# Fused cross-attention, self-attention and expert kernel: hand-written synchronisation revised across the output projection, the attention unit ring, the score splitting and the expert loop

A Trainium2 kernel in raw Bass, reviewed for correctness before it was run.

## The reference

~~~python
import numpy as np
import jax
import jax.numpy as jnp
def _softmax(x, axis=-1):
    return jax.nn.softmax(x, axis=axis)
def _gelu(x):
    return jax.nn.gelu(x, approximate=True)
def _silu(x):
    return jax.nn.silu(x)
def _sigmoid(x):
    return jax.nn.sigmoid(x)
def _layernorm(x, axis=-1, eps=1e-05):
    m = jnp.mean(x, axis=axis, keepdims=True)
    v = jnp.var(x, axis=axis, keepdims=True)
    return (x - m) / jnp.sqrt(v + eps)
def _scatter_add(tgt, idx, src, axis=0):
    return tgt.at[idx].add(src)
def _segment_sum(src, seg, n):
    return jax.ops.segment_sum(src, seg, n)
kernel_name = 'mk_xattn_ffn_d2_seqx_r4_1fb8e3'
def setup_inputs(seed: int=0):
    np.random.seed(seed)
    _w = jnp.asarray
    def _rec_inputs():
        import jax
        import jax.numpy as jnp
        _rk = jax.random.key(seed)
        x = 7.22e-05 + 1 * jax.random.normal(jax.random.fold_in(_rk, 1), (2, 1024, 256), jnp.float32)
        _lenS = 1024 - jax.random.randint(jax.random.fold_in(_rk, 7), (2,), 0, max(1, 1024 // 4) + 1, jnp.int32)
        _lenS2 = 64 - jax.random.randint(jax.random.fold_in(_rk, 8), (2,), 0, max(1, 64 // 4) + 1, jnp.int32)
        _ctx_1024P = jax.random.normal(jax.random.fold_in(_rk, 11), (2, 16, 256), jnp.float32)
        _ctx_1024c = jax.random.dirichlet(jax.random.fold_in(_rk, 511), 0.3 * jnp.ones((16,), jnp.float32), (2, 64))
        _ctx_1024t = jnp.einsum('bsk,bkd->bsd', _ctx_1024c, _ctx_1024P)
        _ctx_1024t = _ctx_1024t * jax.lax.rsqrt(jnp.mean(jnp.square(_ctx_1024t)) + 1e-12) * 0.953939
        ctx_1024 = 4.13588e-05 + 0.999923 * (_ctx_1024t + 0.3 * jax.random.normal(jax.random.fold_in(_rk, 611), (2, 64, 256), jnp.float32))
        return (x, ctx_1024)
    x, ctx_1024 = _rec_inputs()
    def _L0_xattn_setup():
        import jax, jax.numpy as jnp
        import numpy as np
        D_MODEL = 256
        NUM_HEADS = 16
        D_K = D_MODEL // NUM_HEADS
        B, S = (4, 512)
        key = jax.random.key(seed)
        ks = jax.random.split(key, 11)
        scale = 1.0 / np.sqrt(D_MODEL)
        inp = {'query': jax.random.normal(ks[0], (B, S, D_MODEL), dtype=jnp.float32), 'key': jax.random.normal(ks[1], (B, S, D_MODEL), dtype=jnp.float32), 'value': jax.random.normal(ks[2], (B, S, D_MODEL), dtype=jnp.float32), 'Wq': jax.random.normal(ks[3], (D_MODEL, D_MODEL), dtype=jnp.float32) * scale, 'bq': jnp.zeros((D_MODEL,), dtype=jnp.float32), 'Wk': jax.random.normal(ks[4], (D_MODEL, D_MODEL), dtype=jnp.float32) * scale, 'bk': jnp.zeros((D_MODEL,), dtype=jnp.float32), 'Wv': jax.random.normal(ks[5], (D_MODEL, D_MODEL), dtype=jnp.float32) * scale, 'bv': jnp.zeros((D_MODEL,), dtype=jnp.float32), 'Wo': jax.random.normal(ks[6], (D_MODEL, D_MODEL), dtype=jnp.float32) * scale, 'bo': jnp.zeros((D_MODEL,), dtype=jnp.float32)}
        return inp
    _L0_xattn_all = _L0_xattn_setup()
    _L0_xattn_in = {k: v for k, v in _L0_xattn_all.items() if k in ('Wq', 'bq', 'Wk', 'bk', 'Wv', 'bv', 'Wo', 'bo')}
    del _L0_xattn_all
    def _L0_ffn_setup():
        import jax, jax.numpy as jnp
        import numpy as np
        DIM, HEADS, FFN, E = (256, 16, 1024, 8)
        B, S = (2, 256)
        EPS = 1e-05
        def _ln(x, g, b):
            mu = jnp.mean(x, axis=-1, keepdims=True)
            var = jnp.mean((x - mu) ** 2, axis=-1, keepdims=True)
            return (x - mu) * jax.lax.rsqrt(var + EPS) * g + b
        key = jax.random.key(seed)
        ks = jax.random.split(key, 20)
        sd = 0.02
        d, f = (DIM, FFN)
        return {'x': jax.random.normal(ks[0], (B, S, d), jnp.float32), 'ln1_g': jnp.ones((d,), jnp.float32), 'ln1_b': jnp.zeros((d,), jnp.float32), 'Wqkv': jax.random.normal(ks[1], (d, 3 * d), jnp.float32) * sd, 'bqkv': jnp.zeros((3 * d,), jnp.float32), 'Wo': jax.random.normal(ks[2], (d, d), jnp.float32) * sd, 'bo': jnp.zeros((d,), jnp.float32), 'ln2_g': jnp.ones((d,), jnp.float32), 'ln2_b': jnp.zeros((d,), jnp.float32), 'gate_w': jax.random.normal(ks[3], (d, E), jnp.float32) * sd, 'W1': jax.random.normal(ks[4], (E, d, f), jnp.float32) * sd, 'b1': jnp.zeros((E, f), jnp.float32), 'W2': jax.random.normal(ks[5], (E, f, d), jnp.float32) * sd, 'b2': jnp.zeros((E, d), jnp.float32), 'rW1': jax.random.normal(ks[6], (d, f), jnp.float32) * sd, 'rb1': jnp.zeros((f,), jnp.float32), 'rW2': jax.random.normal(ks[7], (f, d), jnp.float32) * sd, 'rb2': jnp.zeros((d,), jnp.float32), 'coef_w': jax.random.normal(ks[8], (d, 2), jnp.float32) * sd, 'coef_b': jnp.zeros((2,), jnp.float32)}
    _L0_ffn_all = _L0_ffn_setup()
    _L0_ffn_in = {k: v for k, v in _L0_ffn_all.items() if k in ('ln1_g', 'ln1_b', 'Wqkv', 'bqkv', 'Wo', 'bo', 'ln2_g', 'ln2_b', 'gate_w', 'W1', 'b1', 'W2', 'b2', 'rW1', 'rb1', 'rW2', 'rb2', 'coef_w', 'coef_b')}
    del _L0_ffn_all
    def _L1_xattn_setup():
        import jax, jax.numpy as jnp
        import numpy as np
        D_MODEL = 256
        NUM_HEADS = 16
        HEAD_DIM = D_MODEL // NUM_HEADS
        key = jax.random.key(seed)
        ks = jax.random.split(key, 10)
        B, SQ, SKV = (4, 512, 512)
        s = 1.0 / np.sqrt(D_MODEL)
        return {'query': jax.random.normal(ks[0], (B, SQ, D_MODEL), jnp.float32), 'key_value': jax.random.normal(ks[1], (B, SKV, D_MODEL), jnp.float32), 'Wq': jax.random.normal(ks[2], (D_MODEL, D_MODEL), jnp.float32) * s, 'bq': jnp.zeros((D_MODEL,), jnp.float32), 'Wk': jax.random.normal(ks[3], (D_MODEL, D_MODEL), jnp.float32) * s, 'bk': jnp.zeros((D_MODEL,), jnp.float32), 'Wv': jax.random.normal(ks[4], (D_MODEL, D_MODEL), jnp.float32) * s, 'bv': jnp.zeros((D_MODEL,), jnp.float32), 'Wo': jax.random.normal(ks[5], (D_MODEL, D_MODEL), jnp.float32) * s, 'bo': jnp.zeros((D_MODEL,), jnp.float32)}
    _L1_xattn_all = _L1_xattn_setup()
    _L1_xattn_in = {k: v for k, v in _L1_xattn_all.items() if k in ('Wq', 'bq', 'Wk', 'bk', 'Wv', 'bv', 'Wo', 'bo')}
    del _L1_xattn_all
    def _L1_ffn_setup():
        import jax, jax.numpy as jnp
        import numpy as np
        B, S, D, F, E = (4, 512, 256, 1024, 4)
        key = jax.random.key(seed)
        ks = jax.random.split(key, 8)
        sd = 1.0 / np.sqrt(D)
        sf = 1.0 / np.sqrt(F)
        return {'x': jax.random.normal(ks[0], (B, S, D), dtype=jnp.float32), 'W1': jax.random.uniform(ks[1], (E, D, F), jnp.float32, -sd, sd), 'b1': jax.random.uniform(ks[2], (E, F), jnp.float32, -sd, sd), 'W2': jax.random.uniform(ks[3], (E, F, D), jnp.float32, -sf, sf), 'b2': jax.random.uniform(ks[4], (E, D), jnp.float32, -sf, sf), 'Wu': jax.random.uniform(ks[5], (D, 1), jnp.float32, -sd, sd), 'bu': jax.random.uniform(ks[6], (1,), jnp.float32, -sd, sd)}
    _L1_ffn_all = _L1_ffn_setup()
    _L1_ffn_in = {k: v for k, v in _L1_ffn_all.items() if k in ('W1', 'b1', 'W2', 'b2', 'Wu', 'bu')}
    del _L1_ffn_all
    return {'x': x, 'ctx_1024': ctx_1024, 'L0_xattn_Wq': _L0_xattn_in['Wq'], 'L0_xattn_bq': _L0_xattn_in['bq'], 'L0_xattn_Wk': _L0_xattn_in['Wk'], 'L0_xattn_bk': _L0_xattn_in['bk'], 'L0_xattn_Wv': _L0_xattn_in['Wv'], 'L0_xattn_bv': _L0_xattn_in['bv'], 'L0_xattn_Wo': _L0_xattn_in['Wo'], 'L0_xattn_bo': _L0_xattn_in['bo'], 'L0_ffn_ln1_g': _L0_ffn_in['ln1_g'], 'L0_ffn_ln1_b': _L0_ffn_in['ln1_b'], 'L0_ffn_Wqkv': _L0_ffn_in['Wqkv'], 'L0_ffn_bqkv': _L0_ffn_in['bqkv'], 'L0_ffn_Wo': _L0_ffn_in['Wo'], 'L0_ffn_bo': _L0_ffn_in['bo'], 'L0_ffn_ln2_g': _L0_ffn_in['ln2_g'], 'L0_ffn_ln2_b': _L0_ffn_in['ln2_b'], 'L0_ffn_gate_w': _L0_ffn_in['gate_w'], 'L0_ffn_W1': _L0_ffn_in['W1'], 'L0_ffn_b1': _L0_ffn_in['b1'], 'L0_ffn_W2': _L0_ffn_in['W2'], 'L0_ffn_b2': _L0_ffn_in['b2'], 'L0_ffn_rW1': _L0_ffn_in['rW1'], 'L0_ffn_rb1': _L0_ffn_in['rb1'], 'L0_ffn_rW2': _L0_ffn_in['rW2'], 'L0_ffn_rb2': _L0_ffn_in['rb2'], 'L0_ffn_coef_w': _L0_ffn_in['coef_w'], 'L0_ffn_coef_b': _L0_ffn_in['coef_b'], 'L1_xattn_Wq': _L1_xattn_in['Wq'], 'L1_xattn_bq': _L1_xattn_in['bq'], 'L1_xattn_Wk': _L1_xattn_in['Wk'], 'L1_xattn_bk': _L1_xattn_in['bk'], 'L1_xattn_Wv': _L1_xattn_in['Wv'], 'L1_xattn_bv': _L1_xattn_in['bv'], 'L1_xattn_Wo': _L1_xattn_in['Wo'], 'L1_xattn_bo': _L1_xattn_in['bo'], 'L1_ffn_W1': _L1_ffn_in['W1'], 'L1_ffn_b1': _L1_ffn_in['b1'], 'L1_ffn_W2': _L1_ffn_in['W2'], 'L1_ffn_b2': _L1_ffn_in['b2'], 'L1_ffn_Wu': _L1_ffn_in['Wu'], 'L1_ffn_bu': _L1_ffn_in['bu']}
def reference(x, ctx_1024, L0_xattn_Wq, L0_xattn_bq, L0_xattn_Wk, L0_xattn_bk, L0_xattn_Wv, L0_xattn_bv, L0_xattn_Wo, L0_xattn_bo, L0_ffn_ln1_g, L0_ffn_ln1_b, L0_ffn_Wqkv, L0_ffn_bqkv, L0_ffn_Wo, L0_ffn_bo, L0_ffn_ln2_g, L0_ffn_ln2_b, L0_ffn_gate_w, L0_ffn_W1, L0_ffn_b1, L0_ffn_W2, L0_ffn_b2, L0_ffn_rW1, L0_ffn_rb1, L0_ffn_rW2, L0_ffn_rb2, L0_ffn_coef_w, L0_ffn_coef_b, L1_xattn_Wq, L1_xattn_bq, L1_xattn_Wk, L1_xattn_bk, L1_xattn_Wv, L1_xattn_bv, L1_xattn_Wo, L1_xattn_bo, L1_ffn_W1, L1_ffn_b1, L1_ffn_W2, L1_ffn_b2, L1_ffn_Wu, L1_ffn_bu):
    import jax
    import jax.numpy as jnp
    def _L0_xattn_ref(query, key, value, Wq, bq, Wk, bk, Wv, bv, Wo, bo):
        import jax, jax.numpy as jnp
        import numpy as np
        D_MODEL = 256
        NUM_HEADS = 16
        D_K = D_MODEL // NUM_HEADS
        B, S = (4, 512)
        b, sq, _ = query.shape
        sk = key.shape[1]
        Q = query @ Wq + bq
        K = key @ Wk + bk
        V = value @ Wv + bv
        Q = Q.reshape(b, sq, NUM_HEADS, D_K).transpose(0, 2, 1, 3)
        K = K.reshape(b, sk, NUM_HEADS, D_K).transpose(0, 2, 1, 3)
        V = V.reshape(b, sk, NUM_HEADS, D_K).transpose(0, 2, 1, 3)
        scores = jnp.einsum('bhqd,bhkd->bhqk', Q, K) / jnp.sqrt(jnp.float32(D_K))
        attn = jax.nn.softmax(scores, axis=-1)
        out = jnp.einsum('bhqk,bhkd->bhqd', attn, V)
        out = out.transpose(0, 2, 1, 3).reshape(b, sq, D_MODEL)
        return out @ Wo + bo
    def _L0_ffn_ref(x, ln1_g, ln1_b, Wqkv, bqkv, Wo, bo, ln2_g, ln2_b, gate_w, W1, b1, W2, b2, rW1, rb1, rW2, rb2, coef_w, coef_b):
        import jax, jax.numpy as jnp
        import numpy as np
        DIM, HEADS, FFN, E = (256, 16, 1024, 8)
        B, S = (2, 256)
        EPS = 1e-05
        def _ln(x, g, b):
            mu = jnp.mean(x, axis=-1, keepdims=True)
            var = jnp.mean((x - mu) ** 2, axis=-1, keepdims=True)
            return (x - mu) * jax.lax.rsqrt(var + EPS) * g + b
        b, s, d = x.shape
        h, dh = (HEADS, d // HEADS)
        xn = _ln(x, ln1_g, ln1_b)
        qkv = xn @ Wqkv + bqkv
        q, k, v = jnp.split(qkv, 3, axis=-1)
        q = q.reshape(b, s, h, dh)
        k = k.reshape(b, s, h, dh)
        v = v.reshape(b, s, h, dh)
        scores = jnp.einsum('bqhd,bkhd->bhqk', q, k) / jnp.sqrt(jnp.float32(dh))
        attn = jax.nn.softmax(scores, axis=-1)
        ctx = jnp.einsum('bhqk,bkhd->bqhd', attn, v).reshape(b, s, d)
        x = x + ctx @ Wo + bo
        xn2 = _ln(x, ln2_g, ln2_b)
        xt = xn2.reshape(b * s, d)
        probs = jax.nn.softmax(xt @ gate_w, axis=-1)
        gate_val = jnp.max(probs, axis=-1, keepdims=True)
        expert_idx = jnp.argmax(probs, axis=-1)
        oh = jax.nn.one_hot(expert_idx, E, dtype=xt.dtype)
        xe = jnp.einsum('te,td->etd', oh, xt)
        he = jax.nn.gelu(jnp.einsum('etd,edf->etf', xe, W1) + b1[:, None, :], approximate=False)
        ye = jnp.einsum('etf,efd->etd', he, W2) + b2[:, None, :]
        moe_out = jnp.einsum('te,etd->td', oh, ye) * gate_val
        rm = jax.nn.gelu(xt @ rW1 + rb1, approximate=False) @ rW2 + rb2
        coef = jax.nn.softmax(xt @ coef_w + coef_b, axis=-1)
        ff = moe_out * coef[:, 0:1] + rm * coef[:, 1:2]
        return x + ff.reshape(b, s, d)
    def _L1_xattn_ref(query, key_value, Wq, bq, Wk, bk, Wv, bv, Wo, bo):
        import jax, jax.numpy as jnp
        import numpy as np
        D_MODEL = 256
        NUM_HEADS = 16
        HEAD_DIM = D_MODEL // NUM_HEADS
        B, SQ, _ = query.shape
        SKV = key_value.shape[1]
        H, Dh = (NUM_HEADS, HEAD_DIM)
        Q = (query @ Wq.T + bq).reshape(B, SQ, H, Dh).transpose(0, 2, 1, 3)
        K = (key_value @ Wk.T + bk).reshape(B, SKV, H, Dh).transpose(0, 2, 1, 3)
        V = (key_value @ Wv.T + bv).reshape(B, SKV, H, Dh).transpose(0, 2, 1, 3)
        scale = jnp.asarray(np.sqrt(Dh), query.dtype)
        scores = jnp.einsum('bhqd,bhkd->bhqk', Q, K) / scale
        weights = jax.nn.softmax(scores, axis=-1)
        attn = jnp.einsum('bhqk,bhkd->bhqd', weights, V)
        attn = attn.transpose(0, 2, 1, 3).reshape(B, SQ, H * Dh)
        return attn @ Wo.T + bo
    def _L1_ffn_ref(x, W1, b1, W2, b2, Wu, bu):
        import jax, jax.numpy as jnp
        import numpy as np
        B, S, D, F, E = (4, 512, 256, 1024, 4)
        n_exp = W1.shape[0]
        seq = x.shape[1]
        u = jax.nn.sigmoid(jnp.einsum('bsd,do->bso', x, Wu) + bu)[..., 0]
        k = jnp.clip(jnp.ceil(u * n_exp), 1, n_exp).astype(jnp.int32)
        h = jax.nn.relu(jnp.einsum('bsd,edf->bsef', x, W1) + b1)
        y = jnp.einsum('bsef,efd->bsed', h, W2) + b2
        s_idx = jnp.arange(seq)
        out = jnp.zeros_like(x)
        for i in range(1, n_exp + 1):
            e_idx = (s_idx + i - 1) % n_exp
            y_i = jnp.take_along_axis(y, e_idx[None, :, None, None], axis=2)[:, :, 0, :]
            w = jnp.where(k >= i, u / i, 0.0)
            out = out + w[..., None] * y_i
        return out
    x = x + _L0_xattn_ref(_layernorm(x, axis=-1), ctx_1024, ctx_1024, L0_xattn_Wq, L0_xattn_bq, L0_xattn_Wk, L0_xattn_bk, L0_xattn_Wv, L0_xattn_bv, L0_xattn_Wo, L0_xattn_bo)
    x = x + _L0_ffn_ref(_layernorm(x, axis=-1), L0_ffn_ln1_g, L0_ffn_ln1_b, L0_ffn_Wqkv, L0_ffn_bqkv, L0_ffn_Wo, L0_ffn_bo, L0_ffn_ln2_g, L0_ffn_ln2_b, L0_ffn_gate_w, L0_ffn_W1, L0_ffn_b1, L0_ffn_W2, L0_ffn_b2, L0_ffn_rW1, L0_ffn_rb1, L0_ffn_rW2, L0_ffn_rb2, L0_ffn_coef_w, L0_ffn_coef_b)
    x = x + _L1_xattn_ref(_layernorm(x, axis=-1), ctx_1024, L1_xattn_Wq, L1_xattn_bq, L1_xattn_Wk, L1_xattn_bk, L1_xattn_Wv, L1_xattn_bv, L1_xattn_Wo, L1_xattn_bo)
    x = x + _L1_ffn_ref(_layernorm(x, axis=-1), L1_ffn_W1, L1_ffn_b1, L1_ffn_W2, L1_ffn_b2, L1_ffn_Wu, L1_ffn_bu)
    return x
_drawn_inputs = setup_inputs
def setup_inputs(seed=0):
    import zlib
    import numpy as np
    out = dict(_drawn_inputs(seed))
    spreads = {'L0_xattn_bq': (0.0, 0.393),
     'L0_xattn_bk': (0.0, 2.0),
     'L0_xattn_bv': (0.0, 0.1),
     'L0_xattn_bo': (0.0, 0.1),
     'L0_ffn_ln1_g': (1.0, 0.6),
     'L0_ffn_ln1_b': (0.0, 0.8),
     'L0_ffn_bqkv': (0.0, 0.502),
     'L0_ffn_bo': (0.0, 0.1),
     'L0_ffn_ln2_g': (1.0, 0.6),
     'L0_ffn_ln2_b': (0.0, 0.8),
     'L0_ffn_b1': (0.0, 0.8),
     'L0_ffn_b2': (0.0, 0.8),
     'L0_ffn_rb1': (0.0, 2.0),
     'L0_ffn_rb2': (0.0, 2.0),
     'L0_ffn_coef_b': (0.0, 0.8),
     'L1_xattn_bq': (0.0, 2.0),
     'L1_xattn_bk': (0.0, 2.0),
     'L1_xattn_bv': (0.0, 0.8),
     'L1_xattn_bo': (0.0, 0.8)}
    factors = {'L0_ffn_Wqkv': 2.856,
     'L0_ffn_gate_w': 8.0,
     'L0_ffn_W1': 8.0,
     'L0_ffn_W2': 8.0,
     'L0_ffn_coef_w': 7.351,
     'L1_ffn_b1': 64.0,
     'L1_ffn_b2': 54.524,
     'L0_ffn_rW1': 6.674,
     'L0_ffn_rW2': 3.714,
     'L1_ffn_W1': 4.705,
     'L1_ffn_W2': 3.556,
     'L1_ffn_Wu': 8.0}
    for name, (base, spread) in spreads.items():
        noise = np.random.default_rng([zlib.crc32(name.encode()), seed]).standard_normal(out[name].shape)
        drawn = base * np.exp(spread * noise) if base else spread * noise
        out[name] = jnp.asarray(drawn.astype(out[name].dtype))
    for name, factor in factors.items():
        out[name] = (out[name] * factor).astype(out[name].dtype)
    return out
~~~

## The kernel before

This version failed with a data race:

~~~text
PsumBankConflict: PSUM bank conflict (core 0): DVE READ(PS) and the earlier PE WRITE(PS) both use PSUM bank 6, partitions 0-31, and nothing orders them: the earlier instruction is PE instruction #120 and engine DVE is only synchronized with PE instructions through #118. Two engines may not access one 2048-byte PSUM bank within the same 32-partition quadrant at the same time, reads included and whether or not their bytes overlap (here partitions 0-127 on PE and 0-127 on DVE): the bank is one single-ported RAM per partition and the hardware does not arbitrate. On trn2 the NEFF runs to completion and NRT reports TRAINIUM_NC_ERROR_TYPE_PSUM_COLLISION (NRT_EXEC_COMPLETED_WITH_ERR, code 1004), a colliding read can return corrupted data and a colliding Activation or DVE write is mostly dropped; measured for every pairing of a PE write, an Activation read or write and a DVE read or write in one block, clean across quadrants and across banks. Order the two with a semaphore wait, or put them on different banks. (neuron-cc's scheduler fences such pairs, in a pass concourse does not run; Tile serializes the accesses to each PSUM bank.)
Prior Instruction I-764 :  PE Matmult out=[dt.float32@PS_set+3328:[[4096, 128], [1, 256]]] in=[dt.float32@arena_set+34176:[[35456, 128], [1, 256]], dt.float32@arena_set+20400:[[35456, 128], [1, 128]]] start_tensor_calc=False stop_tensor_calc=True tile_size=(128, 128) tile_position=(0, 0)  update:S[x0_wo_ready]++1
[cut]
~~~

Parts that the change does not touch are left out, as marked.

~~~python
from contextlib import ExitStack
import concourse.bass as bass
from concourse import mybir
ALU = mybir.AluOpType
ACT = mybir.ActivationFunctionType
F32 = mybir.dt.float32
BF16 = mybir.dt.bfloat16
AX_X = mybir.AxisListType.X
P = 128
B, S, D = 2, 1024, 256
T = B * S
NT = T // P
NBLK = T // 512
KD = D // P
H, DH = 16, 16
CTX = 64
FF = 1024
KF = FF // P
E0, E0R, E1 = 8, 9, 4
EPS = 1e-5
SCALE = 0.25
NG = H // 4
NU = B * NG
QT = S // P
NSTK = 3
ARENA = 35456
PAR_O = 20
H_FREE = 4
QPART = (0, 0, 1, 0, 2, 1)
KPART = (0, 1, 0, 2, 0, 1)
KS = 16 * len(QPART)
KM = KS + 3
# ... lines 33 to 41 left out
class XSems:
    NAMES = ("k_psum", "k_ready", "kbd_ready", "v_psum", "v_biased", "vbd_ready", "q_psum",
             "q_ready", "s_ready", "max_ready", "s_shifted", "p_ready", "pt_psum", "pt_act", "pt_dve",
             "av_ready", "recip_ready", "at_ready", "wo_ready", "x_biased", "x_done")
    def __init__(self, sem, n):
        for name in self.NAMES:
            self.__dict__[name] = sem(f"x{n}_{name}")
class FSems:
    NAMES = ("weights0", "weights1", "h_psum", "h_done", "o_psum", "o_free", "ct_psum", "ct_ready",
# ... lines 51 to 54 left out
def block_kernel(nc, A, out):
    ctx = ExitStack()
    with ctx:
        def sb(name, shape, dt=F32):
            return ctx.enter_context(nc.sbuf_tensor(name, shape, dt))
        def sem(name):
            return ctx.enter_context(nc.semaphore(name))
# ... lines 62 to 97 left out
        AR = sb("arena", [P, ARENA])
# ... lines 99 to 121 left out
        split = [at(3 * KD * T // 2, BF16).rearrange("p (a k t) -> p a k t", a=3, k=KD) for _ in range(2)]
        stk = [at(4 * S // 2, BF16).rearrange("p (h t) -> p h t", h=4) for _ in range(2 * NSTK)]
        qstk, kstk = stk[:NSTK], stk[NSTK:]
        vones = at(NT * H // 2 * 48).rearrange("p (t h c) -> p t h c", t=NT, c=48)
        ptb = at(2 * S).rearrange("p (n q) -> p n q", n=2)
# ... lines 127 to 137 left out
        w2 = at(2 * KF * D).rearrange("p (n k d) -> p n k d", n=2, k=KF)
        hT = at(2 * KF * 512).rearrange("p (n k t) -> p n k t", n=2, k=KF)
        cT = at(T)
        rt = [at(NT * E0) for _ in range(8)]
        assert off[0] <= ARENA - 12 * D
        def v_and_ones(t, h):
            return vones[:, t, h // 2, 16 * (h % 2):16 * (h % 2) + 32]
        PS = ctx.enter_context(nc.psum_tensor("PS", [P, 8, 512], F32))
        load = sem("load")
        load2 = sem("load2")
        wload = sem("wload")
        const = sem("const")
        ctx_turned = sem("ctx_turned")
        ctx_ready = sem("ctx_ready")
        LN = [LNSems(sem, n) for n in range(5)]
        X = [XSems(sem, n) for n in range(2)]
        F = [FSems(sem, n) for n in range(2)]
        qk_psum = sem("qk_psum")
        high_ready = sem("high_ready")
        rest_ready = sem("rest_ready")
        mid_ready = sem("mid_ready")
        low_ready = sem("low_ready")
        vs_psum = sem("vs_psum")
        vs_ready = sem("vs_ready")
        ones_ready = sem("ones_ready")
        stacked = [sem(f"stacked{n}") for n in range(NSTK)]
        unit_used = sem("unit_used")
        ring_full = sem("ring_full")
        ring_free = sem("ring_free")
        max_joined = sem("max_joined")
        msplit_ready = sem("msplit_ready")
        msplit_tmp = sem("msplit_tmp")
        mrow_landed = sem("mrow_landed")
        st_full = sem("st_full")
        exp_done = sem("exp_done")
        av_done = sem("av_done")
        o_full = sem("o_full")
        o_copied = sem("o_copied")
        rsum_ready = sem("rsum_ready")
        y_biased = sem("y_biased")
        a_turned = sem("a_turned")
        a_ready = sem("a_ready")
        so_psum = sem("so_psum")
        y_ready = sem("y_ready")
        x2_ready = sem("x2_ready")
        x_joined = sem("x_joined")
        r_psum = sem("r_psum")
        r_step = sem("r_step")
        r_exp = sem("r_exp")
        r_step1 = sem("r_step1")
        r_exp1 = sem("r_exp1")
        c_ready = [sem("c_ready0"), sem("c_ready1")]
        out_stored = sem("out_stored")
        NLOAD = [0]
        def jobs_after(u):
            return 65 * (min(u, NU - 2) + 2) + 2 * (u + 1)
        JOBS = jobs_after(NU - 1)
# ... lines 195 to 198 left out
        def _(sp):
            def ld(dst, src):
                sp.dma_start(dst, src).then_inc(load, 16)
                NLOAD[0] += 16
            ld(x[:, :, :], A["x"].rearrange("(t p) d -> p t d", p=P))
            ld(ident[:, :], A["ident"])
            ld(ctxm[:, :], A["ctx"])
            ld(cols[:, 0:10, :], A["cols"])
            ld(rows[:, :, :], A["rows"].unsqueeze(0).broadcast_to([P, 6, D]))
            ld(head_mask[:, :], A["head_mask"])
            ld(pair_mask[:, :], A["pair_mask"])
            for tile, name in ((wq, "Wq0"), (wk, "Wk0"), (wv, "Wv0"), (wo, "Wo0")):
                ld(tile, w_of(name))
            assert NLOAD[0] == 16 * 11
            n2 = 0
            for tile, name in ((w_qkv, "Wqkv"), (w_self_o, "WoS"), (w_route, "w_route")):
                sp.dma_start(tile[:, :, :], w_of(name)).then_inc(load2, 16)
                n2 += 16
            for dst, src in ((w_u[:, :, 0], A["w_u"]), (coef_b[:, :], A["coef_b"].unsqueeze(0).broadcast_to([P, 2])),
                             (bu[:, :], A["bu"].unsqueeze(0).broadcast_to([P, 1])),
                             (b1_0[:, :, :], A["b1_0"]), (b1_1[:, :, :], A["b1_1"]),
                             (b2_0[:, :], A["b2_0"]), (b2_1[:, :], A["b2_1"]),
                             (step_inv[:, :], A["step_inv"]), (step_thr[:, :], A["step_thr"]),
                             (first8[:, :], A["first8"])):
                sp.dma_start(dst, src).then_inc(load2, 16)
                n2 += 16
            assert n2 == 16 * 13
            def stack_unit(u):
                b, g = divmod(u, NG)
                if u >= NSTK:
                    sp.wait_ge(unit_used, u - NSTK + 1)
                for parts, which, dst in ((QPART, 0, qstk), (KPART, 1, kstk)):
                    for i, part in enumerate(parts):
                        for j in range(4):
                            row = (g % 2) * 64 + 16 * j
                            sp.dma_start(dst[u % NSTK][16 * i:16 * i + 16, j, :],
                                         split[which][row:row + 16, part, g // 2, b * S:(b + 1) * S])\
                                .then_inc(stacked[u % NSTK], 16)
            sp.wait_ge(high_ready, 2 * KD * NBLK)
            sp.wait_ge(mid_ready, 2 * KD * NBLK)
            sp.wait_ge(low_ready, 2 * KD * NBLK)
            for u in range(NSTK - 1):
                stack_unit(u)
            for u in range(NU):
                sp.wait_ge(msplit_ready, 2 * (u + 1))
                for i in range(3):
                    sp.dma_start(qstk[u % NSTK][KS + i:KS + i + 1, :, :].rearrange("p h t -> p (h t)"),
                                 msplit[0:32, i, :]).then_inc(mrow_landed, 16)
                if u + NSTK - 1 < NU:
                    stack_unit(u + NSTK - 1)
            def experts(n, a1, a2, count):
                f = F[n]
                def one(e, par):
                    sp.wait_ge(f.o_psum, PAR_O + NT * (e - 1))
                    sp.dma_start(w1[:, par, :, :], a1[bass.ds(e, 1)].rearrange("a (k p) f -> p (a k) f", p=P))\
                        .then_inc((f.weights0, f.weights1)[par], 16)
                    sp.dma_start(w2[:, par, :, :], a2[bass.ds(e, 1)].rearrange("a (k p) f -> p (a k) f", p=P))\
                        .then_inc((f.weights0, f.weights1)[par], 16)
                with sp.Fori(0, count // 2) as pair:
                    one(pair * 2, 0)
                    one(pair * 2 + 1, 1)
                if count % 2:
                    one(count - 1, 0)
            sp.wait_ge(ring_free, JOBS)
            experts(0, A["W1_0"], A["W2_0"], E0R)
            sp.wait_ge(F[0].o_free, PAR_O + NT * E0R)
            for tile, name in ((wq, "Wq1"), (wk, "Wk1"), (wv, "Wv1"), (wo, "Wo1")):
                sp.dma_start(tile, w_of(name)).then_inc(wload, 16)
            sp.wait_ge(X[1].x_done, NT)
            experts(1, A["W1_1"], A["W2_1"], E1)
            sp.wait_ge(F[1].o_free, PAR_O + NT * E1)
            sp.dma_start(out.rearrange("(t p) d -> p t d", p=P), x[:, :, :]).then_inc(out_stored, 16)
            sp.wait_ge(out_stored, 16)
        @block.tensor
        def _(pe):
# ... lines 274 to 284 left out
            def cross(n):
# ... lines 286 to 328 left out
                    for h in range(8):
                        last = nc.tensor.transpose(PS[:, 4 + h // 4, (h % 4) * P:(h % 4 + 1) * P],
                                                   pbuf[:, t % 3, h * P:(h + 1) * P], ident[:, :])
                    last.then_inc(s.pt_psum, 1)
                def weigh(blk):
                    b = blk // (NBLK // B)
                    pe.wait_ge(s.pt_act, 4 * blk + 4)
                    pe.wait_ge(s.pt_dve, 4 * blk + 4)
                    for m in range(KD):
                        if m:
                            pe.wait_ge(s.at_ready, KD * blk + m)
                        elif blk:
                            pe.wait_ge(s.x_done, 4 * blk)
                        for j in range(4):
                            mm(PS[32 * j:32 * j + 32, 6, :], vbd[:, b, 4 * m + j, :], pT[:, blk % 2, 4 * m + j, :],
                               start=True, stop=True)
                        for j in range(4):
                            last = mm(PS[32 * j:32 * j + 32, 7, :], pair_mask[:, :], pT[:, blk % 2, 4 * m + j, :],
                                      start=True, stop=True)
                        last.then_inc(s.av_ready, 1)
                    pe.wait_ge(s.at_ready, KD * (blk + 1))
                    for sub in range(4):
                        for m in range(KD):
                            last = mm(PS[:, 6 + sub // 2, (sub % 2) * D:(sub % 2 + 1) * D],
                                      aT[:, blk % 2, m, sub * P:(sub + 1) * P], wo[:, m, :],
                                      start=(m == 0), stop=(m == KD - 1))
                        last.then_inc(s.wo_ready, 1)
                scores(0)
                for t in range(NT):
                    if t + 1 < NT:
                        scores(t + 1)
                    turn_p(t)
                    if t % 4 == 3:
                        weigh(t // 4)
            def self_attention():
                pe.wait_ge(load2, 16 * 13)
                pe.wait_ge(X[0].x_done, NT)
                for w in range(2):
                    for m in range(KD):
                        for blk in range(NBLK):
                            i = (w * KD + m) * NBLK + blk
                            if i < 4:
                                pe.wait_ge(LN[1].xt_ready, 4 * blk + 4)
                            if i >= 4:
                                pe.wait_ge(rest_ready, i - 3)
                            for k in range(KD):
                                last = mm(PS[:, 4 + i % 4, :], w_qkv[:, k, w * D + m * P:w * D + (m + 1) * P],
                                          xT[:, k, blk * 512:(blk + 1) * 512], start=(k == 0), stop=(k == KD - 1))
                            last.then_inc(qk_psum, 1)
                for t in range(NT):
                    if t >= 4:
                        pe.wait_ge(vs_ready, t - 3)
                    for k in range(KD):
# ... lines 382 to 385 left out
                pe.wait_ge(rest_ready, 2 * KD * NBLK)
                pe.wait_ge(ones_ready, 1 + NSTK)
                job = 0
                step = 0
                for u in range(-1, NU):
                    v = u + 1
                    if v < NU:
                        pe.wait_ge(stacked[v % NSTK], 16 * 48 * (v // NSTK + 1))
                    if u >= 0:
                        pe.wait_ge(mrow_landed, 48 * (u + 1))
                    b, g = divmod(max(u, 0), NG)
                    def weigh(n, kt, j):
# ... lines 398 to 400 left out
                        for half in range(2):
                            last = mm(PS[32 * j:32 * j + 32, 6 + half, :], v_and_ones(b * QT + kt, 4 * g + j),
                                      ptb[:, n % 2, half * 512:(half + 1) * 512],
                                      start=(kt == 0), stop=(kt == QT - 1))
                        last.then_inc(av_done, 1)
                    for s in range(32):
                        kt, j = divmod(s, 4)
                        if u >= 0:
                            if step >= 2:
                                pe.wait_ge(exp_done, step - 1)
                            for half in range(2):
                                last = mm(PS[:, 2 * (step % 2) + half, :],
                                          kstk[u % NSTK][0:KM, j, kt * P:(kt + 1) * P],
                                          qstk[u % NSTK][0:KM, j, half * 512:(half + 1) * 512],
                                          start=True, stop=True)
                            last.then_inc(st_full, 1)
                        if v < NU:
                            jj, qt = divmod(s, QT)
                            for half in range(2):
                                if job >= 2:
                                    pe.wait_ge(ring_free, job - 1)
                                mm(PS[:, 4 + job % 2, :], qstk[v % NSTK][0:KS, jj, qt * P:(qt + 1) * P],
                                   kstk[v % NSTK][0:KS, jj, half * 512:(half + 1) * 512],
                                   start=True, stop=True).then_inc(ring_full, 1)
                                job += 1
# ... lines 426 to 464 left out
            def route(n):
# ... lines 466 to 471 left out
                else:
                    pe.wait_ge(X[1].x_done, NT)
                for t in range(NT):
                    for k in range(KD):
# ... lines 476 to 490 left out
                pe.wait_ge(F[n].b2_done, NT)
            def experts(n, count):
                s = F[n]
                def one(e, par):
                    pe.wait_ge((s.weights0, s.weights1)[par], 32 + 16 * (e - par))
                    for tb in range(NBLK + 1):
                        if tb < NBLK:
                            for f in range(KF):
                                i = tb * KF + f
                                pe.wait_ge(s.h_done, 32 * e + i + 1)
                                for k in range(KD):
                                    last = mm(PS[:, i % 4, :], w1[:, par, k, f * P:(f + 1) * P],
                                              xT[:, k, tb * 512:(tb + 1) * 512], start=(k == 0), stop=(k == KD - 1))
                                last.then_inc(s.h_psum, 1)
                        if tb >= 1:
                            tp = tb - 1
                            pe.wait_ge(s.h_done, 32 * e + H_FREE + KF * (tp + 1))
                            for sub in range(4):
                                i = tp * 4 + sub
                                pe.wait_ge(s.o_free, 16 * e + PAR_O - 3 + i)
                                for f in range(KF):
                                    last = mm(PS[:, 4 + i % 4, 0:D], hT[:, tp % 2, f, sub * P:(sub + 1) * P],
                                              w2[:, par, f, :], start=(f == 0), stop=(f == KF - 1))
                                last.then_inc(s.o_psum, 1)
                with pe.Fori(0, count // 2) as pair:
                    one(pair * 2, 0)
                    one(pair * 2 + 1, 1)
                if count % 2:
                    one(count - 1, 0)
            pe.wait_ge(load, 16 * 11)
            for k in range(KD):
# ... lines 522 to 537 left out
        def _(act):
            run = nc.scalar.activation
            def evacuate_norm(n, gain=None, bias=None):
                s = LN[n]
                act.wait_ge(s.mean_var, NT)
                run(std[:, :], mv[:, :, 1], ACT.Sqrt, bias=eps[:, :]).then_inc(s.std, 1)
                if n == 1:
                    act.wait_ge(s.rstd, 3)
                    run(std[:, :], vtmp[:, :], ACT.Sqrt, bias=eps[:, :]).then_inc(s.std, 1)
                for t in range(NT):
                    act.wait_ge(s.turned, t + 1)
                    dst, src = xT[:, :, t * P:(t + 1) * P], PS[:, t % 4, 0:D].rearrange("p (k t) -> p k t", k=KD)
                    if gain is None:
                        run(dst, src, ACT.Copy).then_inc(s.xt_ready, 1)
                    else:
                        for k in range(KD):
                            last = run(dst[:, k, :], src[:, k, :], ACT.Identity, bias=cols[:, bias, k:k + 1],
                                       scale=cols[:, gain, k:k + 1])
                        last.then_inc(s.xt_ready, 1)
            def cross(n):
                s = X[n]
                bq, bk = ((BQ0, BK0), (BQ1, BK1))[n]
                act.wait_ge(s.k_psum, 1)
                for m in range(KD):
                    last = run(kT[:, m, :], PS[:, 4, m * P:(m + 1) * P], ACT.Identity, bias=cols[:, bk, m:m + 1])
                last.then_inc(s.k_ready, 1)
                for i in range(KD * NBLK):
                    m, blk = divmod(i, NBLK)
                    act.wait_ge(s.q_psum, i + 1)
                    run(qT[:, m, blk * 512:(blk + 1) * 512], PS[:, 6 + i % 2, :], ACT.Identity,
                        bias=cols[:, bq, m:m + 1]).then_inc(s.q_ready, 1)
                def expo(t):
                    act.wait_ge(s.s_shifted, t + 1)
                    run(pbuf[:, t % 3, :], pbuf[:, t % 3, :], ACT.Exp, scale=SCALE).then_inc(s.p_ready, 1)
                def evacuate(t):
                    blk, sub = divmod(t, 4)
                    act.wait_ge(s.pt_psum, t + 1)
                    if sub == 0 and blk >= 2:
                        act.wait_ge(s.av_ready, KD * (blk - 1))
                    run(pT[:, blk % 2, 0:4, sub * P:(sub + 1) * P],
                        PS[:, 4, :].rearrange("p (h q) -> p h q", h=4), ACT.Copy).then_inc(s.pt_act, 1)
                expo(0)
# ... lines 580 to 583 left out
            def self_attention():
                def high(i):
                    w, m, blk = i // 8, i // 4 % 2, i % 4
                    act.wait_ge(qk_psum, i + 1)
                    run(split[w][:, 0, m, blk * 512:(blk + 1) * 512], PS[:, 4 + i % 4, :], ACT.Identity,
                        bias=cols[:, (BQS, BKS)[w], m:m + 1]).then_inc(high_ready, 1)
                def middle(i):
                    w, m, blk = i // 8, i // 4 % 2, i % 4
                    act.wait_ge(rest_ready, i + 1)
                    run(split[w][:, 1, m, blk * 512:(blk + 1) * 512], rres[:, i % 2, :], ACT.Copy)\
                        .then_inc(mid_ready, 1)
# ... lines 595 to 600 left out
                for u in range(NU):
                    for s in range(32):
                        step = 32 * u + s
                        act.wait_ge(st_full, step + 1)
                        if step >= 2:
                            act.wait_ge(av_done, step - 1)
                        run(ptb[:, step % 2, :], PS[:, 2 * (step % 2):2 * (step % 2) + 2, :].rearrange("p a q -> p (a q)"),
                            ACT.Exp, scale=SCALE).then_inc(exp_done, 1)
                    act.wait_ge(av_done, 32 * (u + 1))
                    if u >= 1:
                        act.wait_ge(ring_free, jobs_after(u - 1))
                    run(oT[:, 512:1024], PS[:, 7, :], ACT.Copy).then_inc(o_copied, 1)
                for t in range(NT):
                    act.wait_ge(a_turned, t + 1)
                    if t >= 4:
                        act.wait_ge(so_psum, t - 3)
                    run(aTs[:, t % 4, :, :], PS[:, t % 4, 0:D].rearrange("p (k q) -> p k q", k=KD), ACT.Copy)\
                        .then_inc(a_ready, 1)
            def route(n):
                if n == 0:
                    act.wait_ge(r_step, 3)
                    run(rt[2], rt[1], ACT.Exp).then_inc(r_exp, 1)
                    act.wait_ge(r_step, 6)
                    run(rt[4][:, 0:2 * NT], rt[3][:, 0:2 * NT], ACT.Exp).then_inc(r_exp, 1)
                else:
                    act.wait_ge(r_step1, 1)
                    run(rt[1][:, 0:NT], rt[0][:, 0:NT], ACT.Exp, scale=-1.0).then_inc(r_exp1, 1)
                e = (E0R, E1)[n]
                act.wait_ge(F[n].ct_psum, 1)
                run(cT[0:e, :], PS[0:e, 0:4, :].rearrange("p a q -> p (a q)"), ACT.Copy).then_inc(F[n].ct_ready, 1)
            def experts(n, count):
                s = F[n]
                b1 = (b1_0, b1_1)[n]
                func = (ACT.Gelu, ACT.Relu)[n]
                def one(e):
                    for i in range(NBLK * KF):
                        tb, f = divmod(i, KF)
                        act.wait_ge(s.h_psum, 32 * e + i + 1)
                        if f == 0:
                            act.wait_ge(s.o_psum, PAR_O + 16 * e + 4 * (tb - 1))
                        act.wait_ge(const, 1)
                        run(hT[:, tb % 2, f, :], PS[:, i % 4, :], func,
                            bias=b1[:, bass.ds(e, 1), f:f + 1].rearrange("p a c -> p (a c)")).then_inc(s.h_done, 1)
                with act.Fori(0, count) as e:
                    one(e)
            act.wait_ge(load, 16 * 11)
            act.wait_ge(ctx_turned, 1)
            run(ctxT[:, :, :], PS[:, 7, 0:D].rearrange("p (k c) -> p k c", k=KD), ACT.Copy).then_inc(ctx_ready, 1)
            for a in range(2):
                run(ctxT2[:, :, :, a, :], PS[:, 7, 0:D].rearrange("p (k b c) -> p k b c", k=KD, b=B), ACT.Copy)\
                    .then_inc(ctx_ready, 1)
            act.wait_ge(const, 1)
            evacuate_norm(0)
            cross(0)
            evacuate_norm(1, G1, B1)
            self_attention()
            evacuate_norm(2, G2, B2)
            act.wait_ge(load2, 16 * 13)
            route(0)
            experts(0, E0R)
            evacuate_norm(3)
            cross(1)
            evacuate_norm(4)
            route(1)
            experts(1, E1)
        @block.vector
        def _(dve):
            v = nc.vector
            def norm(n, src, ready, before, at_least=None):
                s = LN[n]
# ... lines 671 to 695 left out
            def cross(n):
# ... lines 697 to 706 left out
                v.tensor_tensor(vb, PS[:, 5, :].rearrange("p (b d) -> p b d", b=B),
                                rows[:, bv, :].unsqueeze(1).broadcast_to([P, B, D]), ALU.add).then_inc(s.v_biased, 1)
                dve.wait_ge(s.v_biased, 1)
                for b in range(B):
# ... lines 711 to 717 left out
                    dve.wait_ge(s.max_ready, t + 1)
                    if t >= 3:
                        dve.wait_ge(s.pt_psum, t - 2)
                    v.tensor_tensor(pbuf[:, t % 3, :].rearrange("p (h c) -> p h c", h=H), sc,
                                    mx[:, t % 3, :].unsqueeze(2).broadcast_to([P, H, CTX]), ALU.subtract)\
                        .then_inc(s.s_shifted, 1)
                shift(0)
                for t in range(NT):
                    blk, sub = divmod(t, 4)
                    if t + 1 < NT:
                        shift(t + 1)
                    dve.wait_ge(s.pt_psum, t + 1)
                    if sub == 0 and blk >= 2:
                        dve.wait_ge(s.av_ready, KD * (blk - 1))
                    v.tensor_copy(pT[:, blk % 2, 4:8, sub * P:(sub + 1) * P],
                                  PS[:, 5, :].rearrange("p (h q) -> p h q", h=4)).then_inc(s.pt_dve, 1)
                    if sub < 3:
                        continue
                    for m in range(KD):
                        i = KD * blk + m
                        dve.wait_ge(s.av_ready, i + 1)
                        v.reciprocal(rden[:, m, :], PS[:, 7, :]).then_inc(s.recip_ready, 1)
                        dve.wait_ge(s.recip_ready, i + 1)
                        v.tensor_tensor(aT[:, blk % 2, m, :], PS[:, 6, :], rden[:, m, :], ALU.mult)\
                            .then_inc(s.at_ready, 1)
                    dve.wait_ge(s.x_biased, 1)
                    for c in range(4):
                        tt = 4 * blk + c
                        dve.wait_ge(s.wo_ready, tt + 1)
                        v.tensor_tensor(x[:, tt, :], x[:, tt, :], PS[:, 6 + c // 2, (c % 2) * D:(c % 2 + 1) * D], ALU.add)\
                            .then_inc(s.x_done, 1)
            def self_attention():
                def rest(i):
                    w, m, blk = i // 8, i // 4 % 2, i % 4
                    dve.wait_ge(high_ready, i + 1)
                    if i >= 2:
                        dve.wait_ge(mid_ready, i - 1)
                    v.scalar_tensor_tensor(out=rres[:, i % 2, :], in0=PS[:, 4 + i % 4, :],
                                           scalar=cols[:, (BQS, BKS)[w], m:m + 1],
                                           in1=split[w][:, 0, m, blk * 512:(blk + 1) * 512],
                                           op0=ALU.add, op1=ALU.subtract).then_inc(rest_ready, 1)
                def low(i):
                    w, m, blk = i // 8, i // 4 % 2, i % 4
                    dve.wait_ge(mid_ready, i + 1)
                    v.tensor_tensor(split[w][:, 2, m, blk * 512:(blk + 1) * 512], rres[:, i % 2, :],
                                    split[w][:, 1, m, blk * 512:(blk + 1) * 512], ALU.subtract).then_inc(low_ready, 1)
                n = 2 * KD * NBLK
                for i in range(n):
                    rest(i)
                    if i >= 1:
                        low(i - 1)
                low(n - 1)
                dve.wait_ge(load, 16 * 11)
                for t in range(NT):
                    dve.wait_ge(vs_psum, t + 1)
                    v.tensor_tensor(vones[:, t, :, :].rearrange("p h (a c) -> p h a c", a=3)[:, :, 0::2, :],
                                    PS[:, t % 4, 0:D].rearrange("p (h a c) -> p h a c", h=8, a=2),
                                    rows[:, BVS, :].rearrange("p (h a c) -> p h a c", h=8, a=2), ALU.add)\
                        .then_inc(vs_ready, 1)
                job = 0
                for u in range(-1, NU):
                    w = u + 1
                    if w < NU:
                        for s in range(64):
# ... lines 782 to 787 left out
                    if u >= 0:
                        dve.wait_ge(av_done, 32 * (u + 1))
                        v.tensor_copy(oT[:, 0:512], PS[:, 6, :]).then_inc(o_copied, 1)
                    if w < NU:
# ... lines 792 to 803 left out
                        v.tensor_tensor(msplit[0:32, 2, :], mres[0:32, :], msplit[0:32, 1, :], ALU.subtract)\
                            .then_inc(msplit_ready, 1)
                    if u >= 0:
                        b, g = divmod(u, NG)
# ... lines 808 to 826 left out
                for t in range(NT):
                    if t % 4 == 0:
                        dve.wait_ge(y_biased, t // 4 + 1)
                    dve.wait_ge(so_psum, t + 1)
                    v.tensor_tensor(x2[:, t, :], x2[:, t, :], PS[:, 4 + t % 4, 0:D], ALU.add).then_inc(x2_ready, 1)
            def route_experts():
                n = [0]
# ... lines 834 to 842 left out
                L = PS[:, 4, 0:NT * (E0 + 2)].rearrange("p (t e) -> p t e", t=NT)
# ... lines 844 to 846 left out
                link(v.tensor_tensor(wide(rt[5], 2), L[:, :, E0:E0 + 2],
                                     coef_b[:, :].unsqueeze(1).broadcast_to([P, NT, 2]), ALU.add))
                link(v.tensor_reduce(rt[0][:, NT:2 * NT], wide(rt[5], 2), AX_X, ALU.max))
                link(v.tensor_tensor(wide(rt[3], 2), wide(rt[5], 2), over(rt[0][:, NT:2 * NT], 2), ALU.subtract))
# ... lines 851 to 855 left out
                dve.wait_ge(r_exp, 2)
                link(v.tensor_reduce(rt[0][:, 3 * NT:4 * NT], wide(rt[2]), AX_X, ALU.add))
                link(v.reciprocal(rt[0][:, 4 * NT:5 * NT], rt[0][:, 3 * NT:4 * NT]))
                link(v.tensor_reduce(rt[0][:, 5 * NT:6 * NT], wide(rt[4], 2), AX_X, ALU.add))
                link(v.reciprocal(rt[0][:, 6 * NT:7 * NT], rt[0][:, 5 * NT:6 * NT]))
                link(v.tensor_tensor(wide(rt[5], 2), wide(rt[4], 2), over(rt[0][:, 6 * NT:7 * NT], 2), ALU.mult))
# ... lines 862 to 866 left out
            def route_steps():
# ... lines 868 to 872 left out
                dve.wait_ge(r_psum, 2)
                link(v.tensor_scalar(rt[0][:, 0:NT], PS[:, 4, 0:NT], bu[:, 0:1], None, ALU.add))
                dve.wait_ge(r_exp1, 1)
                link(v.tensor_scalar(rt[2][:, 0:NT], rt[1][:, 0:NT], 1.0, None, ALU.add))
                link(v.reciprocal(rt[3][:, 0:NT], rt[2][:, 0:NT]))
                link(v.tensor_scalar(rt[4][:, 0:NT], rt[3][:, 0:NT], float(E1), None, ALU.mult))
# ... lines 879 to 888 left out
            def second_biases(n):
                for t in range(NT):
                    dve.wait_ge(F[n].b2_psum, t + 1)
                    v.tensor_tensor(x[:, t, :], x[:, t, :], PS[:, 4 + t % 4, 0:D], ALU.add).then_inc(F[n].b2_done, 1)
                dve.wait_ge(F[n].b2_done, NT)
            def experts(n, count):
                s = F[n]
                c = (c0, c1)[n]
                def one(e):
                    for t in range(NT):
                        dve.wait_ge(s.o_psum, PAR_O + 16 * e + t + 1)
                        dve.wait_ge(s.o_free, PAR_O - 15 + 16 * e + t)
                        v.scalar_tensor_tensor(out=x[:, t, :], in0=PS[:, 4 + t % 4, 0:D],
                                               scalar=c[:, t, bass.ds(e, 1)], in1=x[:, t, :],
                                               op0=ALU.mult, op1=ALU.add).then_inc(s.o_free, 1)
                with dve.Fori(0, count) as e:
                    one(e)
            dve.wait_ge(load, 16 * 11)
            norm(0, x, load, 16 * 11, 0)
            cross(0)
            norm(1, x, X[0].x_done, 0)
            self_attention()
            norm(2, x2, x2_ready, 0)
            dve.wait_ge(load2, 16 * 13)
            route_experts()
            dve.wait_ge(x_joined, 1)
            second_biases(0)
            experts(0, E0R)
            norm(3, x, F[0].o_free, PAR_O + NT * E0)
            cross(1)
            norm(4, x, X[1].x_done, 0)
            route_steps()
            second_biases(1)
            experts(1, E1)
        @block.gpsimd
        def _(pool):
            g = nc.gpsimd
            g.memset(eps[:, :], EPS).then_inc(const, 1)
            for n in range(2):
                g.memset(credit[:, 3 * n:3 * n + 1], 0.0).then_inc(F[n].h_done, H_FREE)
                g.memset(credit[:, 3 * n + 1:3 * n + 2], 0.0).then_inc(F[n].o_psum, PAR_O)
                g.memset(credit[:, 3 * n + 2:3 * n + 3], 0.0).then_inc(F[n].o_free, PAR_O)
            def bias(n, row):
                pool.wait_ge(LN[3 * n].normed, NT)
                pool.wait_ge(load, 16 * 11)
                g.tensor_tensor(x[:, :, :], x[:, :, :], rows[:, row, :].unsqueeze(1).broadcast_to([P, NT, D]), ALU.add)\
                    .then_inc(X[n].x_biased, 1)
            bias(0, BO0)
            pool.wait_ge(X[0].x_done, NT)
            g.memset(vones[:, :, :, 16:32], 1.0).then_inc(ones_ready, 1)
            for n in range(NSTK):
                g.memset(kstk[n][KS:KM, :, :], 1.0).then_inc(ones_ready, 1)
            for c in range(4):
                pool.wait_ge(y_ready, 4 * c + 4)
                g.tensor_tensor(x2[:, 4 * c:4 * c + 4, :], x2[:, 4 * c:4 * c + 4, :],
                                rows[:, BOS, :].unsqueeze(1).broadcast_to([P, 4, D]), ALU.add).then_inc(y_biased, 1)
            pool.wait_ge(x2_ready, NT)
            g.tensor_tensor(x[:, :, :], x[:, :, :], x2, ALU.add).then_inc(x_joined, 1)
            bias(1, BO1)
_DRAM = {}
def lay_out(i):
    import numpy as np
    f = {k: np.ascontiguousarray(v) for k, v in i.items()}
    col = lambda a: a.reshape(KD, P).T
    p = np.arange(P)
    step = (np.arange(E1)[None, :] - p[:, None]) % E1
    cols = ["L0_xattn_bq", "L0_xattn_bk", None, None, "L1_xattn_bq", "L1_xattn_bk", "L0_ffn_ln1_g", "L0_ffn_ln1_b",
            "L0_ffn_ln2_g", "L0_ffn_ln2_b"]
    bqkv = f["L0_ffn_bqkv"]
    a = {
        "x": f["x"].reshape(T, D), "ctx": f["ctx_1024"].reshape(B * CTX, D),
        "ident": np.eye(P, dtype=np.float32),
        "head_mask": (p[:, None] // 16 == np.arange(8)[None, :]).astype(np.float32),
        "pair_mask": (p[:, None] // 64 == np.arange(32)[None, :] // 16).astype(np.float32),
        "cols": np.stack([col(f[n]) if n else col(bqkv[(k - 2) * D:(k - 1) * D]) for k, n in enumerate(cols)], axis=1),
        "rows": np.stack([f["L0_xattn_bv"], f["L0_xattn_bo"], bqkv[2 * D:], f["L0_ffn_bo"], f["L1_xattn_bv"],
                          f["L1_xattn_bo"]]),
        "Wqkv": f["L0_ffn_Wqkv"], "WoS": f["L0_ffn_Wo"],
# ... lines 967 to 982 left out
def kernel(**inputs):
    import concourse.bacc as _bacc
    from concourse import mybir as _mybir
    from concourse.bass_utils import run_bass_kernel_spmd as _run
    nc = _bacc.Bacc("TRN2", target_bir_lowering=False, num_devices=1)
    laid = lay_out(inputs)
    arrays = {f"in_{k}": v for k, v in laid.items()}
    aps = {k: nc.dram_tensor(f"in_{k}", v.shape, _mybir.dt.from_np(v.dtype), kind="ExternalInput").ap()
           for k, v in laid.items()}
    out = nc.dram_tensor("out_x", (T, D), F32, kind="ExternalOutput").ap()
# ... lines 993 to 996 left out
~~~

## The change

The revision lets VectorE take each finished PSUM bank of the cross-attention output projection in one two-tile add, so TensorE fills one bank while the other is read. It retires the separate unit counter and lets the attention-value counter release the stacked query and key buffers, with one increment per unit for the split row maxima. It also adds explicit waits where a residual buffer and the ones rows are produced, and unrolls ScalarE's expert loop so that the first-layer bias is a static column.

~~~diff
--- before.py
+++ after.py
@@ -160,9 +160,8 @@
         vs_psum = sem("vs_psum")
         vs_ready = sem("vs_ready")
         ones_ready = sem("ones_ready")
         stacked = [sem(f"stacked{n}") for n in range(NSTK)]
-        unit_used = sem("unit_used")
         ring_full = sem("ring_full")
         ring_free = sem("ring_free")
         max_joined = sem("max_joined")
         msplit_ready = sem("msplit_ready")
@@ -225,9 +224,9 @@
             assert n2 == 16 * 13
             def stack_unit(u):
                 b, g = divmod(u, NG)
                 if u >= NSTK:
-                    sp.wait_ge(unit_used, u - NSTK + 1)
+                    sp.wait_ge(av_done, 32 * (u - NSTK + 1))
                 for parts, which, dst in ((QPART, 0, qstk), (KPART, 1, kstk)):
                     for i, part in enumerate(parts):
                         for j in range(4):
                             row = (g % 2) * 64 + 16 * j
@@ -239,9 +238,9 @@
             sp.wait_ge(low_ready, 2 * KD * NBLK)
             for u in range(NSTK - 1):
                 stack_unit(u)
             for u in range(NU):
-                sp.wait_ge(msplit_ready, 2 * (u + 1))
+                sp.wait_ge(msplit_ready, u + 1)
                 for i in range(3):
                     sp.dma_start(qstk[u % NSTK][KS + i:KS + i + 1, :, :].rearrange("p h t -> p (h t)"),
                                  msplit[0:32, i, :]).then_inc(mrow_landed, 16)
                 if u + NSTK - 1 < NU:
@@ -351,9 +350,10 @@
                         for m in range(KD):
                             last = mm(PS[:, 6 + sub // 2, (sub % 2) * D:(sub % 2 + 1) * D],
                                       aT[:, blk % 2, m, sub * P:(sub + 1) * P], wo[:, m, :],
                                       start=(m == 0), stop=(m == KD - 1))
-                        last.then_inc(s.wo_ready, 1)
+                        if sub % 2:
+                            last.then_inc(s.wo_ready, 1)
                 scores(0)
                 for t in range(NT):
                     if t + 1 < NT:
                         scores(t + 1)
@@ -637,12 +637,11 @@
                         tb, f = divmod(i, KF)
                         act.wait_ge(s.h_psum, 32 * e + i + 1)
                         if f == 0:
                             act.wait_ge(s.o_psum, PAR_O + 16 * e + 4 * (tb - 1))
-                        act.wait_ge(const, 1)
                         run(hT[:, tb % 2, f, :], PS[:, i % 4, :], func,
-                            bias=b1[:, bass.ds(e, 1), f:f + 1].rearrange("p a c -> p (a c)")).then_inc(s.h_done, 1)
-                with act.Fori(0, count) as e:
+                            bias=b1[:, e, f:f + 1]).then_inc(s.h_done, 1)
+                for e in range(count):
                     one(e)
             act.wait_ge(load, 16 * 11)
             act.wait_ge(ctx_turned, 1)
             run(ctxT[:, :, :], PS[:, 7, 0:D].rearrange("p (k c) -> p k c", k=KD), ACT.Copy).then_inc(ctx_ready, 1)
@@ -740,19 +739,21 @@
                         dve.wait_ge(s.recip_ready, i + 1)
                         v.tensor_tensor(aT[:, blk % 2, m, :], PS[:, 6, :], rden[:, m, :], ALU.mult)\
                             .then_inc(s.at_ready, 1)
                     dve.wait_ge(s.x_biased, 1)
-                    for c in range(4):
-                        tt = 4 * blk + c
-                        dve.wait_ge(s.wo_ready, tt + 1)
-                        v.tensor_tensor(x[:, tt, :], x[:, tt, :], PS[:, 6 + c // 2, (c % 2) * D:(c % 2 + 1) * D], ALU.add)\
-                            .then_inc(s.x_done, 1)
+                    for c in range(2):
+                        tt = 4 * blk + 2 * c
+                        dve.wait_ge(s.wo_ready, 2 * blk + c + 1)
+                        v.tensor_tensor(x[:, tt:tt + 2, :], x[:, tt:tt + 2, :],
+                                        PS[:, 6 + c, :].rearrange("p (t d) -> p t d", t=2), ALU.add)\
+                            .then_inc(s.x_done, 2)
             def self_attention():
                 def rest(i):
                     w, m, blk = i // 8, i // 4 % 2, i % 4
                     dve.wait_ge(high_ready, i + 1)
                     if i >= 2:
                         dve.wait_ge(mid_ready, i - 1)
+                        dve.wait_ge(low_ready, i - 1)
                     v.scalar_tensor_tensor(out=rres[:, i % 2, :], in0=PS[:, 4 + i % 4, :],
                                            scalar=cols[:, (BQS, BKS)[w], m:m + 1],
                                            in1=split[w][:, 0, m, blk * 512:(blk + 1) * 512],
                                            op0=ALU.add, op1=ALU.subtract).then_inc(rest_ready, 1)
@@ -936,8 +937,9 @@
             bias(0, BO0)
             pool.wait_ge(X[0].x_done, NT)
             g.memset(vones[:, :, :, 16:32], 1.0).then_inc(ones_ready, 1)
             for n in range(NSTK):
+                pool.wait_ge(ones_ready, n + 1)
                 g.memset(kstk[n][KS:KM, :, :], 1.0).then_inc(ones_ready, 1)
             for c in range(4):
                 pool.wait_ge(y_ready, 4 * c + 4)
                 g.tensor_tensor(x2[:, 4 * c:4 * c + 4, :], x2[:, 4 * c:4 * c + 4, :],
~~~

## The check

The check is the build for the chip, then a run in the instruction-level simulator with its race detector on. The run must end, and the outputs must be finite and agree with the reference within bounds. The ways it can end:

A. it passes
B. a data race: two accesses to the same memory (SBUF, PSUM or DRAM) that nothing orders, a PSUM bank conflict among them
C. a semaphore race: a wait that different increments can meet, or an increment or clear that is not ordered with a wait and can change what the wait sees
D. deadlock or hang: instructions wait on each other for ever, whether the build finds the cycle, the simulator stops, or the run times out
E. NaN or inf turns up in an output or on the way
F. wrong values: finite, but they differ from the reference by more than the check allows
G. a read of memory that was never written or still holds another tile's data, or an access out of bounds
H. the build refuses the kernel: no space, an operand or instruction that the hardware rules do not allow, or a check of the builder such as low-precision accumulation
I. the chip stops the program with an error

## The review, before the run

**Output projection, banks 6 and 7.** The earlier failure was VectorE reading half of bank 6 while TensorE wrote the other half. Now `if sub % 2: last.then_inc(s.wo_ready, 1)` fires after both halves of a bank, giving 2 per block. VectorE waits `2 * blk + c + 1` and reads all of bank `6 + c`.
- Of this pair, TensorE writes only bank 7 while bank 6 is read.
- Reuse by the next block waits `s.x_done, 4 * blk`. Two adds of `then_inc(s.x_done, 2)` give 4 per block and 16 in all, so every `NT` wait is still met.
- A later per-tile wait on `x_done` at an odd value is met by the next even one, after the tile is written.
- The view `(t d) -> p t d` with t=2 matches `x[:, tt:tt + 2, :]`.
- Inside a block, `at_ready` covers VectorE's reads of bank 7 and then bank 6 before TensorE writes either again.

**Stacked buffers.** `stack_unit(u)` overwrites slot `u % 3`, last used by unit u-3. `av_done` rises once per `weigh`, 32 per unit, so `32 * (u - NSTK + 1)` means unit u-3 is complete. TensorE finishes in order, so that unit's score matmuls are done too. For u=3 the wait is 32, reached at the end of unit 0; for u=7 it is 160. VectorE's wait for `av_done` 32(u+1) comes before the split of unit u+1, so SP finds these values already reached and no cycle forms. The row-maximum DMA into partitions 96–98 follows the same wait.

**`msplit_ready`.** The wait drops from 2(u+1) to u+1. The shown increment sits on the last split operation, which reads part 1, and VectorE is in order, so one per unit is enough. A second increment in the omitted lines would release the DMA early. `unit_used` must also have no use left there. These are the places that deserve the least trust, because the text does not show them.

**Residual split.** `rest(i)` waits `low_ready >= i - 1`. The order is rest 0, rest 1, low 0, rest 2, so each wait names an operation already issued. ScalarE's read of `rres` is covered by `mid_ready`. TensorE reuses bank `4 + i % 4` after `rest_ready >= i - 3`, and `rest` follows ScalarE's `high` on the same bank.

**Ones rows.** GpSimd waits 1, 2, 3 on its own increments, and TensorE waits `1 + NSTK` = 4. This is consistent.

**Attention ring.**
- Score banks 0–3 are freed by `exp_done`, `ptb` by `av_done >= step - 1`, and job banks 4 and 5 by `ring_free >= job - 1`.
- `JOBS` = 65·8 + 16 = 536 agrees with 64 score jobs, one turn of the maxima and two output turns per unit.
- Value accumulation starts one group per 32-partition quadrant. The Trainium skill's PSUM page says the starting matmul clears written-bits only in its bank and quadrants, so the four heads do not disturb each other.

**Expert loop.**
- ScalarE now uses Python `e`, with waits 32e+i+1 against 32 increments per trip.
- The credit of 4 on `h_done` matches four h banks.
- `hT` reuse waits 20+16e+4(tb-1), which is the end of block tb-2, also across experts.
- TensorE's `o_free` wait 16e+17+i frees output i-4. VectorE's 16e+5+t orders the previous add to the same x tile.
- Weight waits are 32, 32, 64, and so on, for alternating slots.
- The in-loop `const` wait was redundant: ScalarE waits for it once before `evacuate_norm(0)`.
- `b1[:, e, f:f + 1]` is [128, 1].
- GpSimd's credits precede any engine increment: TensorE's first output needs the `o_free` credit, which follows the `o_psum` credit.

**Numerics and initialisation.** Six bf16 products cover every term through the second correction. Maxima are subtracted before the exponential. `vones` is filled by GpSimd (16:32) and VectorE (the rest). Expert selection and step thresholds are discontinuous, so a small error could flip a token, though expert inputs and weights stay fp32.

**Remaining doubt.** Stages after the first projection lie beyond the point of the reported failure. Arena overlays and several waits are omitted, so a later race is the main alternative.

Chances: A 54%, B 18%, C 3%, D 8%, E 2%, F 8%, G 3%, H 3%, I 1%.

Forecast: A

## The result

The version passed the check.

## Why

**The earlier failure and its repair.** The tool message gives the PE write at `PS_set+3328`. Since 3328 = 6·512 + 256, this is the second half of bank 6, with the accumulation stopping, so it is `sub` 1, `m` 1. Each `sub` has two matmuls, so #120 ends `sub` 1 and #118, up to which VectorE was synchronised, ends `sub` 0. The old code released VectorE after one half, while TensorE filled the other half of the same bank.

Now `if sub % 2:` gives one increment per finished bank, two per block, and VectorE waits `2 * blk + c + 1` before reading `PS[:, 6 + c, :]`. During the read of bank 6, TensorE writes bank 7 of this pair and may run on to the next tile's score and transpose work, but does not write bank 6. The next block's first write to bank 6 waits `pe.wait_ge(s.x_done, 4 * blk)`.

Two slips would have broken this:
- Keeping the old wait form, `tt + 1`: in block 0 with c=1 it asks for 3, but `wo_ready` stands at 2. TensorE posts more only in the next block, after `x_done` reaches 4, and it stands at 2. That is a hang.
- Writing `then_inc(s.x_done, 1)`: after block 0 the value is 2, TensorE waits for 4 in block 1, and VectorE then waits for `av_ready` from that block.

**`unit_used`.** The diff removes its creation and its one wait, and no increment. The new version builds, so no executed line names it any more. The old wait therefore had no increment behind it: `stack_unit(3)` would have waited for 1 for ever, had the run reached it. That hang was not run, because the bank conflict stopped the earlier version first.

The replacement is `sp.wait_ge(av_done, 32 * (u - NSTK + 1))`. For unit 3 it asks for 32, the end of unit 0, which last used that slot. SP calls `stack_unit(3)` in its trip 1, after `msplit_ready` 2. VectorE posts that value only after its own wait for `av_done` 32, so the new wait is already met there and cannot close a cycle.

**`msplit_ready`.** The lines that increment it are unchanged. The wait went from `2 * (u + 1)` to `u + 1`. With two increments per unit, SP could have read `msplit` before its last write, and nothing else shown orders the two; the race detector found nothing. So one per unit is the reading that fits.

On that reading the old wait would also have hung:
- SP's trip 0 would need unit 1's increment.
- VectorE gives it only after unit 1's ring jobs.
- TensorE issues those jobs after `mrow_landed` 48, which SP supplies.

This too was not run.

**Residual buffers.** `rest(i)` reuses `rres[:, i % 2, :]`, which `middle(i - 2)` and `low(i - 2)` read. Before `rest(i)` exactly i−1 lows have been issued, so `low_ready, i - 1` covers `low(i - 2)`. A wait for `i` would hang VectorE on its own later instruction.

**Expert loop.** ScalarE's 32 increments per trip match the waits `32 * e + i + 1`, and `b1[:, e, f:f + 1]` is a [128, 1] bias. The `const` wait removed from the loop is already made before `evacuate_norm(0)`.

**Not settled.** The changes went in together, so the pass does not say which ones were needed. The new `ones_ready` and `low_ready` waits are consistent, but the one run without them stopped at the bank conflict in the first projection, before it reached their places. How near the outputs came to the error bounds is not shown either.

## On a chip

The Trainium skill's ScalarE page says activation results are table approximations, with `exp` measured up to 165 ULP off. No chip run is shown, so values, duration and timing there are open.

## The review in hindsight

The forecast was right. The deciding step was to count `wo_ready` and `x_done` against the waits shown in the new two-tile form, and to see that the read of bank 6 no longer overlaps a write to bank 6.

The review left `unit_used` among the places of least trust, but the printed text allowed more. The diff removes a wait and no increment, so either an unchanged line still incremented it, and the build would fail on the missing name, or nothing ever did. The second case means that the old version carried a hang behind its race. Working this out would have shown why the first of the two SP waits changed; the second turns on how many `msplit_ready` increments a unit makes.

One argument was thin. "VectorE is in order, so one per unit is enough" does not by itself order one VectorE instruction's read after another's write: the Trainium skill's VectorE page measures stale reads between consecutive instructions with no semaphore. The increment on the last split operation vouches for the earlier parts, but VectorE's own reads of them need the waits that VectorE made before the operations that read. The declared `msplit_tmp` may serve for this, but its uses lie in lines left out, so the step, which named a possible second increment there, should have named these waits as well.

## What to carry to other kernels

When a PSUM bank is filled in pieces, signal the reader once per finished bank, check that the next fill waits for the read, then recount every wait on both semaphores whose step size changed. For each semaphore that a change removes or rescales, set all increments against all waits: a first reported failure can hide waits further on that could never be met. A wait on the engine's own earlier work must name only instructions already issued before it.
